# A change to a kernel

A Trainium2 kernel in raw Bass. Each change is traced through the code before it is run; then its result is given, and at the end why.

## The inputs

From the reference program:

~~~python
kernel_name = 'mk_audio_tower_d1_tok_audfeat512_r4_8bbcc0'
~~~

The reference program's inputs, by name, type and shape:

~~~text
x: float32 [8, 750, 128]
L0_tok_WQ: float32 [3, 128, 128]
L0_tok_WK: float32 [3, 128, 128]
L0_tok_WV: float32 [3, 128, 128]
L0_tok_BQ: float32 [128]
L0_tok_BK: float32 [128]
L0_tok_BV: float32 [128]
L0_attn_expand: float32 [128, 544]
L0_attn_project: float32 [256, 128]
L0_attn_position_bias_mult: float32 []
L0_ffn_router_w: float32 [64, 128]
L0_ffn_w1: float32 [512, 128]
L0_ffn_b1: float32 [512]
L0_ffn_w2: float32 [128, 512]
L0_ffn_b2: float32 [128]
~~~

## The kernel

This version passes the check below. Parts that the changes do not touch are left out, as marked.

~~~python
from contextlib import ExitStack
import concourse.bass as bass
from concourse import mybir
F32 = mybir.dt.float32
BF16 = mybir.dt.bfloat16
U32 = mybir.dt.uint32
ALU = mybir.AluOpType
ACT = mybir.ActivationFunctionType
AX = mybir.AxisListType
P = 128
B, LX = 8, 750
TAPS = 3
L = LX - TAPS + 1
NT = -(-L // P)
LP = NT * P
REST = L - (NT - 1) * P
HALF = L // 2
NH, DH = 8, 16
GH = 4
NG = NH // GH
KS = 6 * DH
KM = KS + 2
STEPS = NG * 2 * NT
LAG = 9
RING = 16
CONVS = 6
AHEAD = 6
TERMS = 6
QUARTERS = 2 * NG
QT = NT // 2
QL = QT * P
QW = (QL, L - QL)
BLOCKS = LP // 32
# ... lines 34 to 39 stand in the diff
    eng.wait_ge(sem, value)
def token_attention(nc, ctx, outputs_of, ahead, x, wq, wk, wv, bq, bk, bv):
    hall, out_n, o_done, spread_done, spread = outputs_of
    def sb(name, shape, dt):
        return ctx.enter_context(nc.sbuf_tensor(name, shape, dt))
    def psum(name, shape, dt):
        return ctx.enter_context(nc.psum_tensor(name, shape, dt))
    def sem(name):
        return ctx.enter_context(nc.semaphore(name))
    w_sb = {n: sb("w_" + n, [P, TAPS, P], F32) for n in "qkv"}
    b_col = {n: sb("b_" + n, [P, 1], F32) for n in "qk"}
# ... lines 51 to 55 left out
    xT = sb("xT", [P, 2, LX + 2], F32)
    qk_z = sb("qk_z", [P, 2, L], F32)
    qk_e = sb("qk_e", [P, 2, L], F32)
    parts = {n: sb("parts_" + n, [P, 3, LP], BF16) for n in "qk"}
    q_rep = sb("q_rep", [KM, 2, 2, NH, QL], BF16)
    k_rep = sb("k_rep", [KM, 2, NH, LP], BF16)
# ... lines 62 to 64 left out
    probs = sb("probs", [P, RING, QL], F32)
    out_r = sb("out_r", [P, 2, QL], F32)
    inv_sum = sb("inv_sum", [P, 2, QL // 32], F32)
# ... lines 68 to 75 left out
    loaded = {n: sem("a_loaded_" + n) for n in "qkv"}
    ident_steps = sem("a_ident_steps")
    ident_set = sem("a_ident_set")
    ones_set = sem("a_ones_set")
    v_padded = sem("a_v_padded")
    padded = sem("a_padded")
    x_loaded = [sem(f"a_x_loaded{u}") for u in range(2)]
    p_exp = sem("p_exp")
    p_neg = sem("p_neg")
    p_hi = sem("p_hi")
    p_res = sem("p_res")
    p_mid = sem("p_mid")
    p_split = sem("p_split")
    conv_full = sem("a_conv_full")
    z_copied = sem("a_z_copied")
# ... lines 91 to 96 left out
    qk_split = sem("a_qk_split")
    v_ready = sem("a_v_ready")
    q_rep_done = [sem(f"a_q_rep_done{u}") for u in range(2)]
    k_rep_done = [sem(f"a_k_rep_done{g}") for g in range(NG)]
# ... lines 101 to 112 left out
    o_inv = sem("c_o_inv")
    block = ctx.enter_context(nc.Block())
    PADDED = 5
    def passed(n, which):
        return 4 * n - 2 + ("q", "k", "v0", "v1").index(which) + 1
    def bank_of(n, i):
        if n == 0:
# ... lines 120 to 125 stand in the diff
    def replicate_k(eng, n, g, t):
        eng.dma_start(k_rep[DH * t:DH * (t + 1), n % 2, GH * g:GH * (g + 1), :],
                      parts["k"][GH * DH * g:GH * DH * (g + 1), K_PART[t], :]).then_inc(k_rep_done[g], 16)
    def probs_step(it, s):
        cb, cs = (it, s - LAG) if s >= LAG else (it - 1, s + STEPS - LAG)
        return (cb, cs) if 0 <= cb < B else None
    def pair_slot(n):
        return ps_a[:, n // 2 % 3 * 2:n // 2 % 3 * 2 + 2, :]
    @block.sync
    def _(sp):
        def load_x(n):
# ... lines 137 to 160 stand in the diff
            replicate_k(sp, 0, 1, t)
        def replicate_all_q(n):
            sp.wait_ge(qk_split, 2 * (n - 1) + 1)
            for u in range(2):
                if n > 1:
                    sp.wait_ge(p_ready, (n - 2) * 96 + 72 + 24 * u)
                for t in range(TERMS):
                    replicate_q(sp, n, u, t)
        def replicate_all_k(n):
            sp.wait_ge(qk_split, 2 * (n - 1) + 2)
            for g in range(NG):
                for t in range(TERMS):
                    replicate_k(sp, n, g, t)
        def maxima_rows(mb, k):
            g, u = k // 2, k % 2
            sp.wait_ge(mx_copied, mb * QUARTERS + k + 1)
            sp.dma_start(q_rep[KS:KM, mb % 2, u, GH * g:GH * g + GH, :], max_T[:, :]).then_inc(mx_rows, 16)
        for it in range(B):
# ... lines 179 to 181 left out
            if it == B - 1:
                ahead["load"](sp)
# ... lines 184 to 189 left out
            if n + 1 < B:
                sp.wait_ge(conv_full, CONVS * it + CONVS)
                load_x(n + 1)
# ... lines 193 to 198 left out
        spread(sp, B - 1, 0)
    @block.gpsimd
    def _(pool):
        pool.memset(ident[:, :], 0.0).then_inc(ident_steps, 1)
        pool.wait_ge(ident_steps, 1)
        pool.affine_select(out=ident[:, :], in_=ident[:, :], compare_op=ALU.not_equal, fill=1.0, base=0,
                           pattern=[[-1, P]], channel_multiplier=1).then_inc(ident_steps, 1)
# ... lines 206 to 215 stand in the diff
            t = {"q": qk_e[:, 0, :], "k": qk_e[:, 1, :], "v0": v_e[:, 0:4 * P], "v1": v_e[:, 4 * P:NT * P]}[which]
            pool.wait_ge(z_exped, passed(n, which))
            pool.tensor_scalar(t, t, 1.0, -1.0, ALU.min, ALU.add).then_inc(z_negd, 1)
        def residue(n, w):
            i = "qk".index(w)
            pool.wait_ge(part_1, 2 * (n - 1) + i + 1)
            pool.tensor_tensor(qk_e[:, i, :], qk_z[:, i, :], parts[w][:, 0, 0:L], ALU.subtract).then_inc(qk_resid, 1)
        def third_part(n, w):
# ... lines 224 to 236 stand in the diff
            if u == 0 and cb > 0:
                pool.wait_ge(spread_done[i // 2], SPREAD * cb)
# ... lines 239 to 245 stand in the diff
        for it in range(B):
# ... lines 247 to 257 stand in the diff
            if n < B:
                residue(n, "k")
                negative(n, "v0")
                third_part(n, "k")
                if it == 0:
                    ones_rows(1)
                negative(n, "v1")
            if it == 0:
                ahead["distances"](pool)
            if it == B - 1:
                ahead["constants"](pool)
            weigh_outputs(it, 0)
            if it > 1:
                ahead["scales"](pool, it - 2, plain_wait)
            weigh_outputs(it, 1)
        ahead["second_norm"](pool, 0, plain_wait)
        ahead["residual"](pool, 0)
        ahead["scales"](pool, B - 2, plain_wait)
        weigh_outputs(B - 1, 2)
        for i in range(4):
            ahead["middle_first"](pool, i)
# ... lines 279 to 307 stand in the diff
            act.wait_ge(z_copied, CONVS * n + 5 + r)
            if n > 0:
                act.wait_ge(v_ready, 2 * (n - 1) + r + 1)
            act.activation(v_e[:, t], v_z[:, t], ACT.Exp).then_inc(z_exped, 1)
        def high_part(n, w):
            i = "qk".index(w)
            act.wait_ge(qk_elu, 2 * (n - 1) + i + 1)
            for done in (q_rep_done if w == "q" else k_rep_done):
                act.wait_ge(done, REP * n)
            act.copy(parts[w][:, 0, 0:L], qk_z[:, i, :]).then_inc(part_1, 1)
        def middle_part(n, w):
            i = "qk".index(w)
            act.wait_ge(qk_resid, 2 * (n - 1) + i + 1)
            act.copy(parts[w][:, 1, 0:L], qk_e[:, i, :]).then_inc(part_2, 1)
        def maxima_turned(mb, k):
            m = mb * QUARTERS + k
            act.wait_ge(mx_turned, m + 1)
            if m > 0:
                act.wait_ge(mx_rows, 16 * m)
# ... lines 327 to 352 stand in the diff
        for i in range(1, 4):
            first_exp(i)
# ... lines 355 to 365 stand in the diff
            if it in (1, B - 2):
                ahead["bias_exp"](act, it // (B - 2))
            for s in range(STEPS):
                c = probs_step(it, s)
                for j in range(GH):
                    if c and (it < B or j % 2 == 0):
                        cb, cs = c
                        n, kt, w = GH * cs + j, cs % NT, QW[cs // NT % 2]
                        act.wait_ge(st_full, cb * 96 + n + (2 if it == B else 1))
                        if j == 0 and (cb > 0 or cs >= 4):
                            act.wait_ge(pv_done, cb * STEPS + cs - 3)
                        if it == B:
                            act.activation(probs[0:rows(kt), n % RING:n % RING + 2, 0:w], pair_slot(n)[0:rows(kt), :, 0:w],
                                           ACT.Exp, scale=DH ** -0.5).then_inc(p_ready, 2)
                        else:
                            act.activation(probs[0:rows(kt), n % RING, 0:w], ps_a[0:rows(kt), 3 + n % 3, 0:w], ACT.Exp,
# ... lines 382 to 385 left out
    def _(dve):
        dve.memset(warm_in[:, :], 0.0625).then_inc(warm_set, 1)
        for n in "qk":
            dve.memset(parts[n][:, :, L:LP], 0.0).then_inc(padded, 1)
        dve.memset(neg_max[:, :, :], 0.0).then_inc(padded, 1)
        dve.memset(max_parts[:, :], 0.0).then_inc(padded, 1)
        dve.memset(v_hat[:, :, :, DH:32], 0.0).then_inc(padded, 1)
# ... lines 393 to 413 stand in the diff
            if n == 0 and r == 0:
                dve.wait_ge(loaded["v"], 32)
            dve.wait_ge(conv_full, CONVS * n + 5 + r)
            dve.tensor_tensor(v_z[:, t].rearrange("p (n d) -> p n d", d=P),
                              bank_of(n, 4 + r)[:, 0:nt * P].rearrange("p (n d) -> p n d", d=P),
                              bv_row[:, :].unsqueeze(1).broadcast_to([P, nt, P]), ALU.add).then_inc(z_copied, 1)
        def elu_qk(n, w):
            i = "qk".index(w)
            dve.wait_ge(z_negd, passed(n, w))
            dve.tensor_tensor(qk_z[:, i, :], qk_z[:, i, :], qk_e[:, i, :], ALU.max).then_inc(qk_elu, 1)
        def elu_v(n, r):
            t, nt = slice(4 * r * P, (4, NT)[r] * P), (4, 2)[r]
            dve.wait_ge(z_negd, passed(n, f"v{r}"))
            if n > 1:
                dve.wait_ge(pv_done, (n - 1) * STEPS)
            dve.tensor_tensor(v_hat[:, n % 2, 4 * r * NH:(4 * r + nt) * NH, 0:DH],
                              v_z[:, t].rearrange("p (n d) -> p n d", d=DH),
                              v_e[:, t].rearrange("p (n d) -> p n d", d=DH), ALU.max).then_inc(v_ready, 1)
        def outputs(cb, i):
            k = cb * 4 + i
            dve.wait_ge(pv_done, cb * STEPS + NT * i + NT)
            if k > 1:
                dve.wait_ge(o_done, k - 1)
            dve.transpose(out_r[:, k % 2, :], ps_pv[:, 0:QL]).then_inc(pv_copied, 1)
            dve.wait_ge(pv_copied, k + 1)
            dve.reciprocal(inv_sum[:, k % 2, :], out_r[:, k % 2, :].rearrange("p (b d) -> p b d", d=32)[:, :, DH]).then_inc(o_inv, 1)
        def maxima(mb, k):
# ... lines 441 to 448 left out
            dve.tensor_tensor(max_parts[:, w:2 * w], neg_both[:, :], max_parts[:, 0:w], ALU.subtract).then_inc(mx_split, 1)
# ... lines 450 to 455 left out
                dve.tensor_reduce(neg_max[0:rows(t), 0, col:col + 1], ps_a[0:rows(t), c, :], AX.X, ALU.max, negate=True).then_inc(sc_max, 1)
            else:
                dve.tensor_reduce(neg_max[0:rows(t), 1, col:col + QT + 1:QT],
                                  ps_a[0:rows(t), 2, 0:2 * (L - 512)].rearrange("p (a l) -> p a l", a=2),
                                  AX.X, ALU.max, negate=True).then_inc(sc_max, 1)
        def between(it, s, c):
            n, at = it + 1, (s, c)
# ... lines 463 to 492 stand in the diff
                ahead["statistics"](dve, it - 2, plain_wait, part)
            if it == 1 and at == (13, 0):
                ahead["bias_sigmoid"](dve, 0)
            if 2 <= it <= 5 and at in ((13, 0), (15, 0)):
                ahead["bias_sigmoid"](dve, 2 * it - 3 + s // 15)
        def last(s):
            if s == 0:
# ... lines 500 to 507 stand in the diff
                ahead["split_first"](dve, ps_misc, s - 6)
            if s in (8, 10):
                ahead["rest_first"](dve, (s - 8) // 2)
            if s in (1, 2, 3, 4):
                if s == 1:
                    for done in spread_done:
                        dve.wait_ge(done, SPREAD * (B - 1))
                ahead["statistics"](dve, B - 2, plain_wait, s - 1)
# ... lines 516 to 523 left out
        for it in range(B):
            for s in range(STEPS):
# ... lines 526 to 528 left out
        for s in range(STEPS):
            last(s)
    @block.tensor
    def _(pe):
# ... lines 533 to 538 left out
        def scores_T(it, cb, cs, j):
            g, qh, kt = cs // 12, cs % 12 // NT, cs % NT
            n, h = GH * cs + j, GH * g + j
            out = ps_a[:, 3 + n % 3, :]
            if it == B:
                out = pair_slot(n)[:, j % 2, :]
                if j % 2 == 0 and n < GH * (STEPS - LAG) + 4:
                    pe.wait_ge(sc_max, it * 72)
                if j % 2 == 0 and n > GH * (STEPS - LAG):
                    pe.wait_ge(p_ready, cb * 96 + n - 4)
            elif cb > 0 or n >= 3:
                pe.wait_ge(p_ready, cb * 96 + n - 2)
            else:
                pe.wait_ge(z_copied, (4, 5, CONVS + 2)[n])
            if cb < 2 and n == 0:
                pe.wait_ge(ones_set, cb + 1)
                pe.wait_ge(v_padded, 1)
            if kt == 0 and j == 0:
                pe.wait_ge(mx_rows, 16 * (cb * QUARTERS + cs // NT + 1))
            pe.matmul(out[0:rows(kt), 0:QW[qh]], k_rep[0:KM, cb % 2, h, kt * P:kt * P + rows(kt)],
                      q_rep[0:KM, cb % 2, qh, h, 0:QW[qh]], start=True, stop=True).then_inc(st_full, 1)
        def scores(it, s, c):
            g, t, j = s // 12, s % 12 // 2, s % 2 * 2
            if s > 0 or it > 0:
                pe.wait_ge(sc_max, it * 72 + 3 * s + c - 2)
            else:
                pe.wait_ge(z_copied, c + 1)
            if s % 12 == 0 and c == 0:
                pe.wait_ge(k_rep_done[g], REP * (it + 1))
            if s in (0, 2 * QT) and c == 0:
                pe.wait_ge(q_rep_done[t // QT], REP * (it + 1))
            for i in range(2) if c == 2 else (c,):
                h = GH * g + j + i
                out = ps_a[0:rows(t), 2, (L - 512) * i:(L - 512) * (i + 1)] if c == 2 else ps_a[0:rows(t), c, :]
                last = pe.matmul(out, q_rep[0:KS, it % 2, t // QT, h, t % QT * P:t % QT * P + rows(t)],
                                 k_rep[0:KS, it % 2, h, 512:L] if c == 2 else k_rep[0:KS, it % 2, h, 0:512], start=True, stop=True)
            last.then_inc(sc_full, 1)
        def apply(cb, cs):
            g, kt, w = cs // 12, cs % NT, QW[cs // NT % 2]
            pe.wait_ge(p_ready, cb * 96 + GH * cs + GH)
            if cs == 0:
                pe.wait_ge(v_ready, cb * 2 + 2)
            if kt == 0 and (cb > 0 or cs > 0):
                pe.wait_ge(pv_copied, cb * 4 + cs // NT)
            elif kt == 0:
                pe.wait_ge(z_copied, CONVS)
            for j in range(GH):
                n = GH * cs + j
                last = pe.matmul(ps_pv[32 * j:32 * j + 32, 0:w], v_hat[0:rows(kt), cb % 2, kt * NH + GH * g + j, :],
# ... lines 588 to 601 stand in the diff
        def conv_v(n, t):
            r = t // 4
            if t == 0 and n == 0:
                pe.wait_ge(loaded["v"], 32)
            if t % 4 == 0 and n > 0:
                take(z_copied, CONVS * n + 5 + r)
            for tap in range(TAPS):
                last = pe.matmul(bank_of(n, 4 + r)[0:rows(t), (t % 4) * P:(t % 4 + 1) * P],
                                 xT[:, n % 2, tap + t * P:tap + t * P + rows(t)],
                                 w_sb["v"][:, tap, :], start=(tap == 0), stop=(tap == TAPS - 1))
            if t in (3, NT - 1):
                last.then_inc(conv_full, 1)
# ... lines 614 to 618 left out
        def chunk(it, s):
            n = it + 1
            if n < B:
                if s < 6:
                    conv_tap(n, 2 + s // 3, s % 3)
                elif s < 12:
                    conv_v(n, s - 6)
            if n + 1 < B and s >= STEPS - AHEAD:
                conv_tap(n + 1, (s - 18) // 3, s % 3)
            if it == B and s in (3, 4):
                ahead["turn_first"](pe, take, s - 3)
            if it == B and s in (5, 6, 7, 8):
                ahead["qk_first"](pe, take, s - 5)
        pe.wait_ge(warm_set, 1)
        for _ in range(9):
# ... lines 634 to 640 stand in the diff
            for tap in range(TAPS):
                conv_tap(1, i, tap)
        pe.wait_ge(ident_set, 1)
        pe.wait_ge(padded, PADDED)
        def turn(it, s):
            if s == 0 and it > 0:
                turn_maxima(it - 1, 3)
# ... lines 648 to 687 stand in the diff
                scores_T(B, *c, 1)
            apply_group(B, s)
            turn(B, s)
            if c:
                scores_T(B, *c, 2)
# ... lines 693 to 700 stand in the diff
E2 = 256
NE, CAP = 64, 128
FFN = 512
NF = FFN // P
EPS = 1e-5
PIECES = 8
NEG = -1e30
def gated_ahead(nc, ctx, hall, expand, project, pos_mult, router_T, w1_T, b1, w2_T, b2):
# ... lines 709 to 731 left out
    take_out = sb("take_out", [KS, 2, 2], F32)
# ... lines 733 to 741 left out
    part_a = sb("part_a", [KS, 2, L], BF16)
    left_a = sb("left_a", [KS, 2, L], F32)
    part_b = sb("part_b", [KS, 2, L], BF16)
    qk_rep = sb("qk_rep", [KM, 2, LP], BF16)
    loaded = sem("g_loaded")
# ... lines 747 to 762 left out
    def load(sp):
        for dst, src in ((expand_sb[:, :], expand), (project_sb[:, :, :], project.rearrange("(a p) n -> p a n", a=2)),
                         (router_sb[:, :], router_T), (w1_sb[:, :], w1_T), (w2_sb[:, :, :], w2_T.rearrange("(f p) n -> p f n", f=NF)),
                         (b1_col[:, :], b1), (b2_row[:, :], bass.AP(tensor=b2.tensor, offset=0, ap=[[0, P], [1, P]]))):
            sp.dma_start(dst, src).then_inc(loaded, 16)
    def load_mult(sp):
        sp.dma_start(mult_col[:, :], bass.AP(tensor=pos_mult.tensor, offset=0, ap=[[0, P], [1, 1]])).then_inc(mult_loaded, 16)
    def distances(pool):
        count = [0]
        def step(ins):
            count[0] += 1
            ins.then_inc(dist_made, 1)
# ... lines 775 to 782 left out
    def constants(pool):
        count = [0]
        def step(ins):
            count[0] += 1
            ins.then_inc(made, 1)
# ... lines 788 to 808 left out
        step(pool.memset(qk_rep[KS:KM, 1, :], 1.0))
        assert count[0] == N_MADE
    def bias_exp(act, k):
# ... lines 812 to 815 left out
        act.activation(bias_fac[:, :], bias_fac[:, :], ACT.Exp).then_inc(biased, 1)
    def bias_sigmoid(dve, k):
# ... lines 818 to 820 left out
        else:
            cols = slice(L * (k - 1) // PIECES, L * k // PIECES)
            dve.reciprocal(bias_fac[:, cols], bias_fac[:, cols]).then_inc(biased, 1)
    def repeat_weights(dve):
        dve.wait_ge(loaded, 16 * 7)
        for j in range(2):
            dve.tensor_copy(qk_w[:, j, :, :], expand_sb[:, QK * j:QK * j + QK].unsqueeze(1).broadcast_to([P, 6, QK])).then_inc(by_term, 1)
    def statistics(dve, n, wait_apart, part=None):
        for t in range(NT):
            if part in (None, t // 2):
                dve.bn_stats(st2[:, t, :], hall[:, bass.ds(n * LP + t * P, P)]).then_inc(S["x_stat"], 1)
        if part in (None, 3):
# ... lines 833 to 838 left out
    def scales(pool, n, wait_apart):
        def step(k, ins):
            ins.then_inc(S["x_pool"], 1)
# ... lines 842 to 878 left out
    def qk_first(pe, take, i):
# ... lines 880 to 884 left out
        pe.matmul(bank[0:KS, 0:HALF], qk_w[:, j, :, :].rearrange("p a c -> p (a c)"), nx2T[:, h * HALF:(h + 1) * HALF],
                  start=True, stop=True).then_inc(first_qk, 1)
    def split_first(dve, bank, i):
        j, cols = i // 2, slice(HALF * (i % 2), HALF * (i % 2) + HALF)
# ... lines 889 to 891 left out
        dve.tensor_copy(part_a[:, j, cols], bank[0:KS, 0:HALF]).then_inc(first_high, 1)
        dve.wait_ge(first_high, i + 1)
        dve.scalar_tensor_tensor(left_a[:, j, cols], part_a[:, j, cols], take_out[:, j, 0:1], bank[0:KS, 0:HALF],
                                 ALU.mult, ALU.add).then_inc(first_left, 1)
    def middle_first(pool, i):
        j, cols = i // 2, slice(HALF * (i % 2), HALF * (i % 2) + HALF)
        pool.wait_ge(first_left, i + 1)
        pool.tensor_copy(part_b[:, j, cols], left_a[:, j, cols]).then_inc(first_middle, 1)
    def rest_first(dve, j):
        dve.wait_ge(first_middle, 2 * j + 2)
        dve.scalar_tensor_tensor(qk_rep[0:KS, j, 0:L], part_b[:, j, :], take_out[:, j, 1:2], left_a[:, j, :],
# ... lines 903 to 906 left out
    return dict(
# ... lines 908 to 913 left out
        nx2=nx2, hn=hn, loaded=loaded, made=made, S=S, N_MADE=N_MADE, load=load, load_mult=load_mult, distances=distances,
# ... lines 915 to 919 left out
def order_of(it):
# ... lines 921 to 924 left out
    scores = [("scores", t, 1 if P * (t + 1) <= 512 else 2) for t in range(NT)]
    scores_T = [("scores_T", k, 1 if L - P * k <= 512 else 2) for k in range(NT)]
    add(y, it, ("local", 0, 2), ("values", 0, 2), ("values", 1, 1), *scores[0:3], ("local", 1, 2))
# ... lines 928 to 930 left out
    add(y, it, *scores[3:NT])
# ... lines 932 to 934 left out
    add(y, it, scores_T[0])
    add(z, it - 1, ("ranks", 0, 1))
    add(y, it, *scores_T[1:3])
    add(z, it - 1, ("ffn2", 0, 1))
    add(y, it, *scores_T[3:5])
    add(x, it + 1, ("qk", 0, 2))
    add(y, it, scores_T[5])
    add(x, it + 1, ("qk", 1, 2))
# ... lines 943 to 946 left out
def places():
    at, bank = {}, 0
    for it in range(-1, B + 2):
        for name, unit, i, banks in order_of(it):
            if bank + banks > 8:
                bank = 0
            at[name, unit, i] = (bank, banks)
            bank = (bank + banks) % 8
    return at
AT = places()
def gated_units(nc, ctx, G, outputs_of, out):
    hall, _, _, spread_done, spread = outputs_of
# ... lines 959 to 967 left out
    nx2, hn, loaded, made = (G[n] for n in "nx2 hn loaded made".split())
# ... lines 969 to 971 left out
    gel_l = sb("gel_l", [P, 2, HALF], F32)
# ... lines 973 to 1025 left out
    def halves(name, n, i=0):
        return pair(name, n, i)[:, :, 0:HALF]
# ... lines 1028 to 1030 left out
    def _(sp):
        def rows_of_max(n):
            sp.wait_ge(S["y_maxT"], n + 1)
            sp.dma_start(qk_rep[KS:KM, 0, :], nmax_T[:, :]).then_inc(S["y_rows"], 16)
# ... lines 1035 to 1045 left out
        for it in range(B + 1):
# ... lines 1047 to 1055 left out
    def _(pool):
# ... lines 1057 to 1061 left out
        def differences(n):
# ... lines 1063 to 1066 left out
            pool.tensor_tensor(lg_d[:, :, 0:NE], lg[:, :, :], top[:, :, 0:1].broadcast_to([P, NT, NE]),
                               ALU.subtract).then_inc(S["z_d"], 1)
            pool.tensor_tensor(lg_d[:, :, NE:NE + 1], top[:, :, 1:2], top[:, :, 0:1], ALU.subtract).then_inc(S["z_d"], 1)
# ... lines 1070 to 1088 left out
        for it in range(-1, B + 2):
# ... lines 1090 to 1106 left out
    def _(act):
        act.wait_ge(loaded, 16 * 7)
        act.wait_ge(setup, N_SETUP)
        def normalise_3(n):
            act.wait_ge(S["z_nmr"], n + 1)
            for t in range(NT // 2):
                last = act.activation(nx3[:, t, :], h2[:, n % 2, t, :], ACT.Identity,
                                      scale=rs["zr"][:, t:t + 1], bias=rs["znmr"][:, t:t + 1])
            last.then_inc(S["z_nx3_act"], 1)
        def local(n, j):
# ... lines 1117 to 1119 left out
            act.activation(gel_l[:, j, :], pair("local", n, j)[:, 1, 0:HALF], ACT.Gelu).then_inc(S["x_gel_l"], 1)
# ... lines 1121 to 1127 left out
        def turned_3(n):
            act.wait_ge(S["z_turned"], n + 1)
            act.copy(nx3T[:, :], flat("turn3", n)[:, 0:LP]).then_inc(S["z_nx3T"], 1)
        def hidden(n, f):
# ... lines 1132 to 1134 left out
            if (n, f) == (B - 1, NF - 1):
                for h in range(2):
                    act.activation(hid[:, f, HALF * h:HALF * h + HALF], pair("ffn1", n, f)[:, h, 0:HALF], ACT.Gelu,
                                   bias=b1_col[:, f:f + 1]).then_inc(S["z_hid"], 1)
            else:
                act.activation(in_two(hid[:, f, 0:L]), halves("ffn1", n, f), ACT.Gelu, bias=b1_col[:, f:f + 1]).then_inc(S["z_hid"], 1)
        def turned_max(n):
# ... lines 1142 to 1144 left out
            act.copy(nmax_T[:, :], flat("turn_max", n)[0:2 * NT, 0:P // 2].bitcast(BF16)).then_inc(S["y_maxT"], 1)
        def turned_2(n):
            act.wait_ge(S["x_turned"], n + 1)
            act.copy(nx2T[:, :], flat("turn2", n)[:, 0:LP]).then_inc(S["x_nx2T"], 1)
        def exponential(n, k):
            w = L - P * k
            act.wait_ge(S["y_st"], n * NT + k + 1)
            act.activation(p_raw[0:rows(k), p_off[k]:p_off[k] + w], flat("scores_T", n, k)[0:rows(k), 0:w], ACT.Exp,
                           scale=QK ** -0.5).then_inc(S["y_raw"], 1)
        def router_exp(n):
# ... lines 1155 to 1157 left out
            act.activation(lg_e[:, :, :], lg_d[:, :, :], ACT.Exp).then_inc(S["z_e"], 1)
        def high(n, j):
            act.wait_ge(S["x_qk"], n * 2 + j - 1)
            act.copy(in_two(part_a[:, j, :]), halves("qk", n, j)[0:KS]).then_inc(S["x_part_a"], 1)
        def middle(n, j):
            act.wait_ge(S["x_left"], n * 2 + j - 1)
            act.copy(part_b[:, j, :], left_a[:, j, :]).then_inc(S["x_part_b"], 1)
        def turned_att(n):
            act.wait_ge(S["y_turned"], n + 1)
            act.copy(attT[:, :], flat("turn_att", n)[:, 0:LP]).then_inc(S["y_attT"], 1)
        for it in range(-1, B + 1):
# ... lines 1169 to 1188 left out
            if y or z:
                act.activation(table[:, 1:2], table[:, 0:1], ACT.Exp)
# ... lines 1191 to 1206 left out
    def _(dve):
# ... lines 1208 to 1244 left out
        def places_kept(n):
            dve.wait_ge(S["z_rank"], n * 3 + 1)
            for j, onehot in enumerate((is_1, is_2)):
# ... lines 1248 to 1278 left out
            dve.tensor_reduce(nmax[0:rows(t), t:t + 1], flat("scores", n, t)[0:rows(t), 0:min(P * (t + 1), L)],
                              AX.X, ALU.max, negate=True).then_inc(S["y_max"], 1)
        def maxima(n):
# ... lines 1282 to 1284 left out
            dve.tensor_tensor(nmax_parts[:, NT:2 * NT], nmax[:, :], nmax_parts[:, 0:NT], ALU.subtract).then_inc(S["y_split"], 1)
# ... lines 1286 to 1341 left out
            dve.scalar_tensor_tensor(in_two(left_a[:, j, :]), in_two(part_a[:, j, :]), take_out[:, j, 0:1], halves("qk", n, j)[0:KS],
                                     ALU.mult, ALU.add).then_inc(S["x_left"], 1)
# ... lines 1344 to 1363 left out
        for it in range(-1, B + 2):
# ... lines 1365 to 1421 left out
    def _(pe):
        pe.wait_ge(loaded, 16 * 7)
# ... lines 1424 to 1435 left out
        def turn(o, src):
            for t in range(NT):
                last = pe.transpose(o[:, t * P:(t + 1) * P], src[:, t, :], ident[:, :])
            return last
        def turn_2(n):
            o = take("turn2", n, 0, "x_nx2T", n + 1)
            pe.wait_ge(S["x_nx2"], n + 1)
            turn(o, nx2).then_inc(S["x_turned"], 1)
        def qk(n, j):
# ... lines 1445 to 1467 left out
        def scores(n, t):
            o = take("scores", n, t, "y_max", n * NT + t + 1)
            if t == 0:
                pe.wait_ge(S["x_rep"], n * 2 + 2)
            if n == 0 and t == 0:
                pe.wait_ge(setup, N_SETUP)
            w = min(P * (t + 1), L)
            for a, b in pieces(0, w):
                diag = b == w
                last = pe.matmul(o[0:rows(t), a:b], qk_rep[0:KS, 0, t * P:t * P + rows(t)], qk_rep[0:KS, 1, a:b],
                                 start=True, stop=not diag)
                if diag:
                    last = pe.matmul(o[0:rows(t), t * P:w], ident_bf[0:rows(t), 0:rows(t)], mask_q[0:rows(t), 0:rows(t)],
                                     start=False, stop=True)
            last.then_inc(S["y_sc"], 1)
# ... lines 1483 to 1486 left out
        def scores_T(n, k):
            o = take("scores_T", n, k, "y_raw", n * NT + k + 1)
            if k == 0:
                pe.wait_ge(S["y_rows"], n * 16 + 16)
            w = L - P * k
            for a, b in pieces(0, w):
                diag = a == 0
                last = pe.matmul(o[0:rows(k), a:b], qk_rep[0:KM, 1, k * P:k * P + rows(k)], qk_rep[0:KM, 0, k * P + a:k * P + b],
                                 start=True, stop=not diag)
                if diag:
                    last = pe.matmul(o[0:rows(k), 0:rows(k)], ident_bf[0:rows(k), 0:rows(k)], mask_k[0:rows(k), 0:rows(k)],
                                     start=False, stop=True)
            last.then_inc(S["y_st"], 1)
# ... lines 1500 to 1510 left out
        def turn_att(n):
            o = take("turn_att", n, 0, "y_attT", n + 1)
            pe.wait_ge(S["y_norm"], n + 1)
            turn(o, att).then_inc(S["y_turned"], 1)
# ... lines 1515 to 1524 left out
        def turn_3(n):
# ... lines 1526 to 1531 left out
            turn(o, nx3).then_inc(S["z_turned"], 1)
# ... lines 1533 to 1567 left out
        for it in range(-1, B + 2):
# ... lines 1569 to 1619 left out
def build(nc, x, wq, wk, wv, bq, bk, bv, expand, project, pos_mult, router_T, w1_T, b1, w2_T, b2, out):
    with ExitStack() as whole:
        hall = whole.enter_context(nc.sbuf_tensor("hall", [P, B * LP], F32))
        out_n = whole.enter_context(nc.sbuf_tensor("out_n", [P, NG, BLOCKS, DH], F32))
        o_done = whole.enter_context(nc.semaphore("c_o_done"))
        spread_done = [whole.enter_context(nc.semaphore(f"h_spread_done{g}")) for g in range(NG)]
        def spread(sp, cb, g):
            sp.wait_ge(o_done, cb * 4 + 2 * g + 2)
# ... lines 1628 to 1633 left out
        ahead = gated_ahead(nc, whole, hall, expand, project, pos_mult, router_T, w1_T, b1, w2_T, b2)
# ... lines 1635 to 1666 left out
~~~

## The check

Each version is built for the chip and then run in the instruction-level simulator with its race detector on. The run must end, and the outputs must be finite and agree with the reference within bounds. A version can fail by a data race, a semaphore race, a deadlock, NaN or inf, wrong values, a read of memory that it has not written, or a refusal by the build. The simulator fills memory that was never written with NaN and refuses most reads of bytes that still belong to an earlier tile.

## Change 1, to the kernel above

~~~diff
--- before.py
+++ after.py
@@ -34,6 +34,7 @@
 SPREAD = 16 * GH * (P // 32)
 Q_PART = (0, 0, 0, 1, 1, 2)
 K_PART = (0, 1, 2, 0, 1, 0)
+FIRST = (("k", 0), ("k", 1), ("q", 0), ("q", 1))
 def rows(t):
     return P if t < NT - 1 else REST
 def plain_wait(eng, sem, value):
@@ -120,6 +121,9 @@
             return ps_a[:, i, :] if i < 5 else ps_pv
         return ps_a[:, 5, :] if (n, i) == (1, 1) else ps_misc
     REP = TERMS * 16
+    def first_piece(i):
+        w, u = FIRST[i]
+        return w, slice(QL * u, QL * u + QW[u]), QW[u]
     def replicate_q(eng, n, u, t):
         eng.dma_start(q_rep[DH * t:DH * (t + 1), n % 2, u, :, :],
                       parts["q"][:, Q_PART[t], QL * u:QL * (u + 1)]).then_inc(q_rep_done[u], 16)
@@ -137,24 +141,23 @@
             sp.dma_start(xT[:, n % 2, 0:LX], x[n, :, :]).then_inc(x_loaded[n % 2], 16)
         def load_w(n, w):
             sp.dma_start(w_sb[n][:, :, :], w).then_inc(loaded[n], 16)
+        load_x(0)
+        sp.dma_start(b_col["k"][:, :], bk.rearrange("(c o) -> c o", o=1)).then_inc(loaded["k"], 16)
         load_w("q", wq)
-        load_x(0)
         sp.dma_start(b_col["q"][:, :], bq.rearrange("(c o) -> c o", o=1)).then_inc(loaded["q"], 16)
-        ahead["load_mult"](sp)
-        load_w("k", wk)
-        sp.dma_start(b_col["k"][:, :], bk.rearrange("(c o) -> c o", o=1)).then_inc(loaded["k"], 16)
         load_w("v", wv)
         sp.dma_start(bv_row[:, :], bass.AP(tensor=bv.tensor, offset=0, ap=[[0, P], [1, P]])).then_inc(loaded["v"], 16)
         load_x(1)
+        ahead["load_mult"](sp)
         sp.wait_ge(padded, PADDED)
+        for t, j in sorted(enumerate(K_PART), key=lambda tj: tj[1]):
+            sp.wait_ge((p_hi, p_mid, p_split)[j], 2)
+            replicate_k(sp, 0, 0, t)
         for t, j in sorted(enumerate(Q_PART), key=lambda tj: tj[1]):
-            sp.wait_ge((p_hi, p_mid, p_split)[j], 2)
+            sp.wait_ge((p_hi, p_mid, p_split)[j], 3)
             replicate_q(sp, 0, 0, t)
-        for t, j in sorted(enumerate(K_PART), key=lambda tj: tj[1]):
-            if j > 0:
-                sp.wait_ge((p_hi, p_mid, p_split)[j], 4)
-                replicate_k(sp, 0, 0, t)
-        sp.wait_ge(k_rep_done[0], REP)
+        sp.wait_ge(q_rep_done[0], REP)
+        sp.wait_ge(p_split, 4)
         for t in range(TERMS):
             replicate_q(sp, 0, 1, t)
         for t in range(TERMS):
@@ -206,10 +209,14 @@
         pool.wait_ge(ident_steps, 2)
         pool.tensor_copy(ident_bf[:, :], ident[:, :]).then_inc(ident_set, 1)
         pool.wait_ge(ident_set, 1)
+        def ones_rows(i):
+            pool.memset(k_rep[KS:KM, i, :, :], 1.0).then_inc(ones_set, 1)
+            pool.wait_ge(ones_set, i + 1)
         def first_third(i):
-            w, cols = i // 2, slice(HALF * (i % 2), HALF * (i % 2) + HALF)
+            w, cols, _ = first_piece(i)
             pool.wait_ge(p_mid, i + 1)
-            pool.tensor_tensor(parts["qk"[w]][:, 2, cols], qk_e[:, w, cols], parts["qk"[w]][:, 1, cols], ALU.subtract).then_inc(p_split, 1)
+            pool.tensor_tensor(parts[w][:, 2, cols], qk_e[:, "qk".index(w), cols], parts[w][:, 1, cols], ALU.subtract).then_inc(p_split, 1)
+        ones_rows(0)
         for i in range(4):
             first_third(i)
         def negative(n, which):
@@ -224,13 +231,6 @@
             i = "qk".index(w)
             pool.wait_ge(part_2, 2 * (n - 1) + i + 1)
             pool.tensor_tensor(parts[w][:, 2, 0:L], qk_e[:, i, :], parts[w][:, 1, 0:L], ALU.subtract).then_inc(qk_split, 1)
-        def ones_rows(i):
-            if i == 0:
-                pool.wait_ge(p_split, 4)
-            else:
-                pool.wait_ge(qk_split, 2)
-            pool.memset(k_rep[KS:KM, i, :, :], 1.0).then_inc(ones_set, 1)
-            pool.wait_ge(ones_set, i + 1)
         def weigh_outputs(cb, i):
             k, u = cb * 4 + i, i % 2
             pool.wait_ge(o_inv, k + 1)
@@ -239,7 +239,6 @@
             nb = QL // 32
             pool.tensor_tensor(out_n[:, i // 2, nb * u:nb * u + nb, :], out_r[:, k % 2, :].rearrange("p (b d) -> p b d", d=32)[:, :, 0:DH],
                                inv_sum[:, k % 2, :].unsqueeze(2).broadcast_to([P, nb, DH]), ALU.mult).then_inc(o_done, 1)
-        ones_rows(0)
         ahead["start_scales"](pool)
         negative(0, "v0")
         negative(0, "v1")
@@ -247,11 +246,14 @@
             n = it + 1
             if n < B:
                 negative(n, "q")
-            if it > 0:
+            if it == 0:
+                negative(n, "k")
+            else:
                 weigh_outputs(it - 1, 2)
             if n < B:
                 residue(n, "q")
-                negative(n, "k")
+                if it > 0:
+                    negative(n, "k")
                 third_part(n, "q")
             if it > 0:
                 weigh_outputs(it - 1, 3)
@@ -279,29 +281,34 @@
         weigh_outputs(B - 1, 3)
     @block.scalar
     def _(act):
+        act.dma_start(w_sb["k"][:, :, :], wk).then_inc(loaded["k"], 16)
         act.wait_ge(ident_set, 1)
         act.activation(warm[:, :], ident[:, 0:1], ACT.Exp)
         def first_exp(i):
-            w, cols = i // 2, slice(HALF * (i % 2), HALF * (i % 2) + HALF)
+            w, cols, width = first_piece(i)
             if i % 2 == 0:
-                act.wait_ge(loaded["qk"[w]], 32)
+                act.wait_ge(loaded[w], 32)
             act.wait_ge(conv_full, i + 1)
-            act.activation(qk_e[:, w, cols], bank_of(0, i)[:, 0:HALF], ACT.Exp, bias=b_col["qk"[w]][:, 0:1]).then_inc(p_exp, 1)
+            act.activation(qk_e[:, "qk".index(w), cols], bank_of(0, i)[:, 0:width], ACT.Exp, bias=b_col[w][:, 0:1]).then_inc(p_exp, 1)
         def first_high(i):
-            w, cols = i // 2, slice(HALF * (i % 2), HALF * (i % 2) + HALF)
+            w, cols, _ = first_piece(i)
             act.wait_ge(z_copied, i + 1)
-            act.copy(parts["qk"[w]][:, 0, cols], qk_z[:, w, cols]).then_inc(p_hi, 1)
+            act.copy(parts[w][:, 0, cols], qk_z[:, "qk".index(w), cols]).then_inc(p_hi, 1)
         def first_middle(i):
-            w, cols = i // 2, slice(HALF * (i % 2), HALF * (i % 2) + HALF)
+            w, cols, _ = first_piece(i)
             act.wait_ge(p_res, i + 1)
-            act.copy(parts["qk"[w]][:, 1, cols], qk_e[:, w, cols]).then_inc(p_mid, 1)
+            act.copy(parts[w][:, 1, cols], qk_e[:, "qk".index(w), cols]).then_inc(p_mid, 1)
+        def first_copy_k(u):
+            cols = slice(HALF * u, HALF * u + HALF)
+            act.wait_ge(conv_full, CONVS + 3 + u)
+            act.activation(qk_z[:, 1, cols], bank_of(1, 2 + u)[:, 0:HALF], ACT.Identity, bias=b_col["k"][:, 0:1]).then_inc(z_copied, 1)
         def exp_qk(n, w):
             i = "qk".index(w)
             act.wait_ge(z_copied, CONVS * n + 2 * i + 2)
             if n > 1:
                 act.wait_ge(qk_split, 2 * (n - 2) + i + 1)
             else:
-                act.wait_ge(p_split, 2 * i + 2)
+                act.wait_ge(p_split, 4 - 2 * i)
             act.activation(qk_e[:, i, :], qk_z[:, i, :], ACT.Exp).then_inc(z_exped, 1)
         def exp_v(n, r):
             t = slice(4 * r * P, (4, NT)[r] * P)
@@ -327,26 +334,28 @@
             act.copy(max_T[:, :], ps_misc[0:2 * GH * QT, 0:P // 2].bitcast(BF16)).then_inc(mx_copied, 1)
         def after_exp(it, s, j):
             n, at = it + 1, (s, j)
-            if at == (0, 2) and it > 0:
+            if at == (0, 3) and it > 0:
                 maxima_turned(it - 1, 3)
-            if at in ((6, 2), (12, 2), (18, 2)) and it < B:
+            if at in ((6, 3), (13, 0), (18, 3)) and it < B:
                 maxima_turned(it, s // 6 - 1)
             if n < B:
-                if at == (2, 0):
+                if at == (0, 1):
                     exp_qk(n, "q")
+                if at == ((5, 1) if it > 0 else (9, 3)):
+                    high_part(n, "q")
+                if it == 0 and at in ((3, 0), (6, 1)):
+                    first_copy_k(s // 6)
                 if at == (6, 0):
-                    high_part(n, "q")
-                if at == (7, 0):
                     exp_qk(n, "k")
-                if at == (8, 1):
+                if at == ((8, 1) if it > 0 else (11, 1)):
                     middle_part(n, "q")
-                if at == (10, 0):
+                if at == ((11, 0) if it > 0 else (12, 1)):
                     high_part(n, "k")
-                if at == (12, 0):
+                if at == ((12, 2) if it > 0 else (14, 0)):
                     middle_part(n, "k")
-                if at == (11, 0):
+                if at == (12, 2):
                     exp_v(n, 0)
-                if at == (12, 1):
+                if at == (12, 2):
                     exp_v(n, 1)
         first_exp(0)
         first_high(0)
@@ -355,11 +364,6 @@
             first_middle(i - 1)
             first_high(i)
         first_middle(3)
-        act.wait_ge(padded, PADDED)
-        act.wait_ge(p_hi, 4)
-        for t, j in enumerate(K_PART):
-            if j == 0:
-                replicate_k(act, 0, 0, t)
         exp_v(0, 0)
         exp_v(0, 1)
         for it in range(B + 1):
@@ -393,21 +397,25 @@
         dve.wait_ge(padded, PADDED)
         dve.memset(v_hat[:, :, :, DH:DH + 1], 1.0).then_inc(v_padded, 1)
         def first_elu(i):
-            w, cols = i // 2, slice(HALF * (i % 2), HALF * (i % 2) + HALF)
+            w, cols, width = first_piece(i)
+            c = "qk".index(w)
             dve.wait_ge(p_exp, i + 1)
-            dve.tensor_scalar(qk_e[:, w, cols], qk_e[:, w, cols], 1.0, -1.0, ALU.min, ALU.add).then_inc(p_neg, 1)
+            dve.tensor_scalar(qk_e[:, c, cols], qk_e[:, c, cols], 1.0, -1.0, ALU.min, ALU.add).then_inc(p_neg, 1)
             dve.wait_ge(p_neg, i + 1)
-            dve.scalar_tensor_tensor(qk_z[:, w, cols], bank_of(0, i)[:, 0:HALF], b_col["qk"[w]][:, 0:1], qk_e[:, w, cols],
+            dve.scalar_tensor_tensor(qk_z[:, c, cols], bank_of(0, i)[:, 0:width], b_col[w][:, 0:1], qk_e[:, c, cols],
                                      ALU.add, ALU.max).then_inc(z_copied, 1)
         def first_residue(i):
-            w, cols = i // 2, slice(HALF * (i % 2), HALF * (i % 2) + HALF)
+            w, cols, _ = first_piece(i)
+            c = "qk".index(w)
             dve.wait_ge(p_hi, i + 1)
-            dve.tensor_tensor(qk_e[:, w, cols], qk_z[:, w, cols], parts["qk"[w]][:, 0, cols], ALU.subtract).then_inc(p_res, 1)
+            dve.tensor_tensor(qk_e[:, c, cols], qk_z[:, c, cols], parts[w][:, 0, cols], ALU.subtract).then_inc(p_res, 1)
         def copy_qk(n, i):
             w, cols = i // 2, slice(HALF * (i % 2), HALF * (i % 2) + HALF)
             dve.wait_ge(conv_full, CONVS * n + i + 1)
             if i % 2 == 0 and n > 1:
                 dve.wait_ge(qk_resid, 2 * (n - 2) + w + 1)
+            elif n == 1:
+                dve.wait_ge(p_res, 4)
             dve.tensor_scalar(qk_z[:, w, cols], bank_of(n, i)[:, 0:HALF], b_col["qk"[w]][:, 0:1], None, ALU.add).then_inc(z_copied, 1)
         def copy_v(n, r):
             t, nt = slice(4 * r * P, (4, NT)[r] * P), (4, 2)[r]
@@ -463,30 +471,32 @@
             if n < B:
                 if at == (0, 0):
                     copy_qk(n, 1)
-                if at in ((3, 1), (6, 1)):
+                if it > 0 and at in ((3, 1), (6, 0)):
                     copy_qk(n, 2 + (s - 3) // 3)
-                if at in ((10, 2), (12, 1)):
+                if at in ((11, 0), (12, 0)):
                     copy_v(n, (s - 10) // 2)
-                if at == (4, 1):
+                if it > 0 and at == (2, 2):
                     elu_qk(n, "q")
-                if at == (9, 1):
+                if it > 0 and at == (10, 0):
                     elu_qk(n, "k")
-                if at in ((19, 0), (21, 0)):
-                    elu_v(n, ((19, 0), (21, 0)).index(at))
+                if at in ((15, 2), (18, 0)):
+                    elu_v(n, ((15, 2), (18, 0)).index(at))
             if at == (21, 1) and n + 1 < B:
                 copy_qk(n + 1, 0)
-            if at == (0, 1) and it > 0:
+            if at == (1, 0) and it > 0:
                 maxima(it - 1, 3)
-            if at in ((6, 1), (12, 0), (18, 1)):
+            if at in ((6, 0), (12, 1), (18, 0)):
                 maxima(it, s // 6 - 1)
-            if at in ((17, 0), (23, 0), (4, 2), (11, 0)):
-                i = ((17, 0), (23, 0), (4, 2), (11, 0)).index(at)
+            if at in ((16, 0), (23, 1), (5, 1), (11, 0)):
+                i = ((16, 0), (23, 1), (5, 1), (11, 0)).index(at)
                 if i < 2 or it > 0:
                     outputs(it - i // 2, i)
-            if it == 0 and c == 1 and s in (2, 4):
-                elu_v(0, (s - 2) // 2)
-            if it > 1 and at in ((18, 0), (20, 0), (20, 2), (22, 1)):
-                part = ((18, 0), (20, 0), (20, 2), (22, 1)).index(at)
+            if it == 0 and at in ((9, 0), (10, 0)):
+                elu_v(0, s - 9)
+            if it == 0 and at in ((9, 2), (11, 1)):
+                elu_qk(n, "qk"[(s - 9) // 2])
+            if it > 1 and at in ((19, 0), (20, 0), (20, 1), (22, 0)):
+                part = ((19, 0), (20, 0), (20, 1), (22, 0)).index(at)
                 if part == 0:
                     for done in spread_done:
                         dve.wait_ge(done, SPREAD * (it - 1))
@@ -500,8 +510,8 @@
                 maxima(B - 1, 3)
                 ahead["repeat_weights"](dve)
                 ahead["normalise"](dve, 0)
-            if s in (5, 11):
-                outputs(B - 1, 2 + (5, 11).index(s))
+            if s in (4, 10):
+                outputs(B - 1, 2 + (4, 10).index(s))
             if s in (4, 5):
                 ahead["turned_first"](dve, ps_misc, s - 4)
             if s in (6, 7, 8, 9):
@@ -588,14 +598,22 @@
                                  probs[0:rows(kt), n % RING, 0:w], start=(kt == 0), stop=(kt == NT - 1), tile_position=(0, 32 * j))
             last.then_inc(pv_done, 1)
         def conv_tap(n, i, tap):
-            if tap == 0 and n > 0 and (n, i) != (1, 1):
+            if tap == 0 and (n, i) != (1, 1):
                 take(z_copied, CONVS * n + i + 1)
             if tap == 0 and i == 0:
                 pe.wait_ge(x_loaded[n % 2], 16 * (n // 2) + 16)
-            if tap == 0 and n == 0 and i % 2 == 0:
-                pe.wait_ge(loaded["qk"[i // 2]], 32)
             lo = tap + HALF * (i % 2)
             ins = pe.matmul(bank_of(n, i)[:, 0:HALF], w_sb["qk"[i // 2]][:, tap, :], xT[:, n % 2, lo:lo + HALF],
+                            start=(tap == 0), stop=(tap == TAPS - 1))
+            if tap == TAPS - 1:
+                ins.then_inc(conv_full, 1)
+        def first_conv(i, tap):
+            w, cols, width = first_piece(i)
+            if tap == 0 and i == 0:
+                pe.wait_ge(x_loaded[0], 16)
+            if tap == 0 and i % 2 == 0:
+                pe.wait_ge(loaded[w], 32)
+            ins = pe.matmul(bank_of(0, i)[:, 0:width], w_sb[w][:, tap, :], xT[:, 0, tap + cols.start:tap + cols.stop],
                             start=(tap == 0), stop=(tap == TAPS - 1))
             if tap == TAPS - 1:
                 ins.then_inc(conv_full, 1)
@@ -634,7 +652,7 @@
             pe.matmul(ps_pv[:, :], warm_in[:, 0:P], warm_in[:, :], start=True, stop=True)
         for i in range(4):
             for tap in range(TAPS):
-                conv_tap(0, i, tap)
+                first_conv(i, tap)
         for t in range(NT):
             conv_v(0, t)
         for i in range(2):
@@ -648,40 +666,51 @@
             if s in (6, 12, 18) and it < B:
                 turn_maxima(it, s // 6 - 1)
         def apply_group(it, s):
-            p = s - LAG - 2
+            p = s - LAG - 3
             cb, cs = (it, p) if p >= 0 else (it - 1, p + STEPS)
-            if 0 <= cb < B and cs % 2 == 1:
-                apply(cb, cs - 1)
-                apply(cb, cs)
-        def two_steps(it, s):
-            c = [probs_step(it, s + i) for i in range(2)]
+            if 0 <= cb < B and cs % 3 == 0:
+                for i in range(3):
+                    apply(cb, cs + i)
+        def three_steps(it, s):
+            c = [probs_step(it, s + i) for i in range(3)]
+            scores(it, s, 0)
             if c[0]:
                 scores_T(it, *c[0], 0)
-            scores(it, s, 0)
-            scores(it, s, 1)
             if c[0]:
                 scores_T(it, *c[0], 1)
+            scores(it, s, 1)
             if c[0]:
                 scores_T(it, *c[0], 2)
             scores(it, s, 2)
             apply_group(it, s)
-            turn(it, s)
             if c[0]:
                 scores_T(it, *c[0], 3)
             scores(it, s + 1, 0)
             if c[1]:
                 scores_T(it, *c[1], 0)
-            chunk(it, s)
+            turn(it, s)
             scores(it, s + 1, 1)
             if c[1]:
                 scores_T(it, *c[1], 1)
             scores(it, s + 1, 2)
             if c[1]:
                 scores_T(it, *c[1], 2)
+            chunk(it, s)
             if c[1]:
                 scores_T(it, *c[1], 3)
-            turn(it, s + 1)
+            scores(it, s + 2, 0)
+            if c[2]:
+                scores_T(it, *c[2], 0)
+            scores(it, s + 2, 1)
+            if c[2]:
+                scores_T(it, *c[2], 1)
+            scores(it, s + 2, 2)
+            if c[2]:
+                scores_T(it, *c[2], 2)
             chunk(it, s + 1)
+            if c[2]:
+                scores_T(it, *c[2], 3)
+            chunk(it, s + 2)
         def last_step(s, c):
             if c:
                 scores_T(B, *c, 0)
@@ -693,8 +722,8 @@
                 scores_T(B, *c, 3)
             chunk(B, s)
         for it in range(B):
-            for s in range(0, STEPS, 2):
-                two_steps(it, s)
+            for s in range(0, STEPS, 3):
+                three_steps(it, s)
         for s in range(STEPS):
             last_step(s, probs_step(B, s))
 QK = 16
~~~

### Trace

1. The hunks, in order.
 - Constants and helper: `FIRST` and `first_piece` set the order k0, k1, q0, q1 with widths QL=384 and L-QL=364.
 - Sync queue: loads reordered; k replicas wait for 2, q replicas for 3, then `q_rep_done[0]` and `p_split` 4.
 - Pool: `ones_rows` moved first; `first_third` re-indexed; in iteration 0, `negative(n,"k")` comes earlier.
 - Act: loads `w_sb["k"]`; `first_exp/high/middle` re-indexed; new `first_copy_k` reads batch 1's conv banks, writes `qk_z` and increments `z_copied`; `exp_qk` waits `4 - 2 * i`; the `after_exp` places move; act's own k replicas are dropped.
 - Vector: `first_elu` and `first_residue` re-indexed; `copy_qk` gains a `p_res` 4 wait; the `between` and `last` places move, with `copy_qk(n, 2..3)` only when `it > 0`.
 - Tensor: `first_conv` added; `conv_tap` conditions changed; groups of three steps replace groups of two.

2. Widths. `first_piece(1)` is columns 384:748, width 364; `first_piece(0)` is 0:384, width 384. `first_conv` reads `xT` columns tap+384 to tap+748, at most 750 of 752. Each output is at most 384 fp32, inside one bank of 512. These shapes close.

3. Are the first replicas fed? `replicate_k(sp, 0, 0, t)` reads all columns of a k part. Pieces 0 and 1 are k, so `sp.wait_ge(..., 2)` covers both, and columns 748:768 come under `padded`. `replicate_q(sp, 0, 0, t)` reads columns 0:384, which is piece 2, and the wait is 3. The second q half waits `p_split` 4, the last stage of piece 3. These close.

4. `loaded["k"]` gets 16 from the act queue and 16 from sync. Readers wait for 32, the sum of both complete transfers, so no partial value can satisfy them. Closed.

5. `exp_qk(1, w)` overwrites `qk_e[:, i, :]`. For q, i=0, it waits `p_split` 4; for k, i=1, it waits 2. q is pieces 2 and 3 and k is pieces 0 and 1, so the last readers of the old bytes (`first_third`) are covered.

6. Who raises `z_copied` now? Batch 0 owns 1..6: four `first_elu` and two `copy_v`. This agrees with `pe.wait_ge(z_copied, CONVS)` and with `(4, 5, CONVS + 2)[n]`. Batch 1 owns 7..12. The vector queue's `copy_qk(1, 0)` and `copy_qk(1, 1)`, the latter at (0,0), give 7 and 8. In iteration 0 the vector places (3,1) and (6,0) are disabled by `if it > 0`, so 9 and 10 must come from act's `first_copy_k(0)` and `first_copy_k(1)`. `copy_v(1, 0)` and `copy_v(1, 1)` at (11,0) and (12,0) give 11 and 12.

7. Could 8 and 9 arrive in either order? `first_copy_k(0)` waits `conv_full` 9, raised by the last tap of `conv_tap(1, 2)` in `chunk(0, 2)`. In `three_steps(0, 0)` that chunk follows `scores(0, 2, 2)`, whose wait is `sc_max` 3*2+2-2 = 6. The vector queue issues `copy_qk(1, 1)` at (0,0), well before its sixth maximum, and the Trainium skill describes that queue as strict FIFO. That pair is ordered.

8. Now act's order in iteration 0. The printed lines are:
 `if it == 0 and at in ((3, 0), (6, 1)): first_copy_k(s // 6)`
 `if at == (6, 0): exp_qk(n, "k")`
 At (3,0), s//6 = 0: wait `conv_full` 9, copy, `z_copied` becomes 9. At (6,0): `exp_qk(1, "k")` has i=1 and executes `act.wait_ge(z_copied, CONVS * n + 2 * i + 2)` = 6+2+2 = 10. At (6,1), s//6 = 1: `first_copy_k(1)` would raise `z_copied` to 10. The loop is `for j in range(GH)` inside `for s in range(STEPS)`, so (6,0) precedes (6,1). Act waits for an increment that stands later in its own queue. The call line of `after_exp` is among the omitted ones, but its j argument is that loop's index.

9. Can another increment lift `z_copied` from 9 to 10? The next source is vector's `copy_v(1, 0)` at (11,0), which waits `conv_full` 6+5 = 11. That value needs `conv_v(1, 3)` in `chunk(0, 9)`, and `conv_v(1, 0)` in chunk 6 first calls `take(z_copied, 11)` for `ps_misc`. The body of `take` is left out. Its use fits a wait on the previous holder of the bank. The previous holders are `conv_tap(1, 3)`, freed by `z_copied` 10, then `turn_maxima(0, 0)` at s=6, freed by `mx_copied` 1. `mx_copied` comes from act's `maxima_turned(0, 0)` at (6,3), behind the blocked wait. So tensor cannot get past the turn or chunk 6, `conv_full` stays at 10, and `copy_v(1, 0)` never issues.

10. Is the wait avoidable through the old path? Before the change, `exp_qk` k stood at (7,0) while vector supplied 9 and 10 from its own queue at (3,1) and (6,1), so act waited on a different engine. Later iterations keep that form: for `it > 0` vector copies at (3,1) and (6,0), and act's (6,0) wait is met across engines. Only iteration 0 is self-blocking.

11. The remaining places, briefly. `elu_qk(1,"q")` at (9,2) and `elu_qk(1,"k")` at (11,1) wait `z_negd`, which needs pool's `negative(1, "k")` after act's `z_exped`; this lies downstream of the blocked act. `apply_group` at s=12 handles steps 0 to 2 with p = 0, needing `p_ready` 12; the three steps' probabilities are issued at s = 9, 10, 11, so that grouping is consistent. The ring of 16 with `cs - 3` frees step by step; for cs=4 it needs `pv_done` 1, from the group at s=12, while act reaches cs=4 at s=13. None of these comes before step 8's stop.

12. Weighing. The re-indexed start and its replicas close. The fault met first is in iteration 0: act waits for `z_copied` 10 at (6,0), and only its own instruction at (6,1) can provide that count. It holds on every schedule, since it is program order on one queue. Sync, vector, pool and tensor would run dry behind it. The forecast is a deadlock.

Verdict before the run: it deadlocks (chance of passing: 4 in 100).

### Result

The version deadlocked.

~~~text
DeadlockException: Deadlock detected!
simulate(): machine quiescent with 24 timeline(s) still parked — deadlock:
  core 0 I-100: parked on SemWait { wait: SyncWait { sync_type: semaphore, id: 161, ant_name: Some("b_mx_copied"), wait_mode: sem_ge_imm, wait_value: Some(1), wait_reg: None }, receive_overhead_ns: 0 }
  core 0 I-1090: parked on SemWait { wait: SyncWait { sync_type: semaphore, id: 142, ant_name: Some("a_z_copied"), wait_mode: sem_ge_imm, wait_value: Some(10), wait_reg: None }, receive_overhead_ns: 4 }
  core 0 I-3140: parked on SemWait { wait: SyncWait { sync_type: semaphore, id: 155, ant_name: Some("b_sc_full"), wait_mode: sem_ge_imm, wait_value: Some(23), wait_reg: None }, receive_overhead_ns: 7 }
[cut]
~~~

## Trying a fix

Step 8 found this fault: `a_z_copied` 10 is its count, and `b_sc_full` 23 is vector at (7, 1), behind tensor's `turn(0, 6)`. The message is cut. In iteration 0, `exp_qk(1, "k")` must follow act's `first_copy_k(1)`; moving the reader keeps the copy's place.

~~~diff
--- before.py
+++ after.py
@@ -346,5 +346,5 @@
                 if it == 0 and at in ((3, 0), (6, 1)):
                     first_copy_k(s // 6)
-                if at == (6, 0):
+                if at == ((6, 0) if it > 0 else (6, 2)):
                     exp_qk(n, "k")
                 if at == ((8, 1) if it > 0 else (11, 1)):
~~~

At (6, 1) act waits only for `conv_full` 10, from `chunk(0, 5)`, so the copy raises `z_copied` to 10 before (6, 2) asks for it. The turn at step 6 and `maxima_turned(0, 0)` at (6, 3) can then follow, and `z_exped` keeps its order. The remaining risk is a second fault among the many moved places, above all where the left-out body of `take` or the order of the sync queue matters; the printed counts close. Chance of passing: 85 in 100.

The patched version failed with a data race.

~~~text
RaceCondition: Serialization hazard (Pool instruction with Q7 core 6 writing SBUF partitions 96-111 then Pool instruction with Q7 core 0 writing SBUF partitions 96-111): the earlier instruction is Pool instruction #23 and engine Pool is only synchronized with Pool instructions through #21 when the current instruction issues; two Q7 cores both reading, or both writing, the same 16 SBUF partitions at the same time can corrupt data and hang the Pool engine (seen on trn2 hardware). Make the Pool engine wait for the earlier instruction's completion before it issues the current one.
Earlier instruction:
I-669 :  PL TensorTensor wait:S[a_part_2]>=2 out=[dt.bfloat16@parts_k_set+1536:[[2304, 128], [1, 748]]] in=[dt.float32@qk_e_set+748:[[1496, 128], [1, 748]], dt.bfloat16@parts_k_set+768:[[2304, 128], [1, 748]]] op=AluOpType.subtract  update:S[a_qk_split]++1
Current instruction:
[cut]
~~~

### A second try, on top of the first

The deadlock is gone; a race that it hid now shows. The earlier instruction, I-669, waits `a_part_2` 2 and raises `a_qk_split`: it is `third_part(1, "k")`. The current one is cut, but the next printed Pool instruction is `ones_rows(1)`, a memset of `k_rep[KS:KM, 1, :, :]`. KS is 96, and cores count from the operand's start, so core 0 writes partitions 96 and 97 while core 6 may still write 96 to 111 of `parts["k"]`. Disjoint bytes do not help. The change set this off by dropping `pool.wait_ge(qk_split, 2)`, so Pool is synchronized only through #21. A repair that leaves the memset in its place has to await #23 before it; `qk_split` 2 is its completion. `ones_rows(0)` directly follows the wait for `ident_set` 1, so it can stay early.

~~~diff
--- before.py
+++ after.py
@@ -211,4 +211,6 @@
         pool.wait_ge(ident_set, 1)
         def ones_rows(i):
+            if i == 1:
+                pool.wait_ge(qk_split, 2)
             pool.memset(k_rep[KS:KM, i, :, :], 1.0).then_inc(ones_set, 1)
             pool.wait_ge(ones_set, i + 1)
~~~

`qk_split` rises once for q and once for k, both from Pool itself before this wait, so 2 is reached and covers #22 and #23 as well. No deadlock can come from it, since both increments stand earlier in the queue. The wait for `ones_set` still guards the instruction behind the memset. What remains open is a later race in the iterations that the run had not reached. Chance of passing: 84 in 100.

The patched version passed the check.

The last run confirms that both faults are gone for this check: the first run lost the deadlock with the moved reader, and the second passed with the Pool wait restored. The patched version was not run on a chip. It cures both and keeps the rest of the change: `exp_qk(1, "k")` issues two places later in iteration 0, and the memset of `ones_rows(1)` no longer overlaps `third_part(1, "k")`.

## Why change 1 failed

The first deciding rule comes from the code: a wait holds back everything behind it in its queue, so it cannot be met by an increment placed there. The Trainium skill's PSUM page calls the ScalarE queue strict FIFO, so a chip would hang too (not run). The old order was safe because vector supplied those counts to another queue.

The second rule is that program order does not order the Q7 cores of the Pool engine against each other. The Trainium skill's GPSIMD page says that consecutive Pool instructions are no barrier between cores, and the tool adds that two cores writing the same 16 partitions at once can corrupt data and hang the engine, as seen on trn2 hardware. Queue order alone is thus not enough even where the bytes are disjoint. Before the change, a wait on the completion of the preceding subtraction stood in front of the memset and protected these lines.

The trace in hindsight. Step 8 decided the first run. One side remark in step 11 is false: `elu_qk(1, "q")` waits for `passed(1, "q")` = 3, which pool's `negative(1, "q")` gives after the exponential at (0,1), so of the two only `elu_qk(1, "k")` needs `negative(1, "k")`. The forecast does not rest on it. Step 9 rests on the left-out bodies of `take` and `turn_maxima`, and step 8 on the unprinted call line of `after_exp`; the parked waits fit both. Step 1 noted that `ones_rows` moved first, but not that it lost `pool.wait_ge(p_split, 4)` and `pool.wait_ge(qk_split, 2)`. The second loss was a fault of its own, which the deadlock hid until the first try. The patched version restores that wait for `i == 1` and passes without the first. Its pass also bears out, in the simulator, that the re-indexed start of steps 2 to 5 and the moved places of step 11 close.

To carry over. When a semaphore increment moves from one engine to another, list the waits in the new engine's own queue that cannot be met without that increment, and check that it is issued before each of them, in the first iteration as well. When a wait is dropped on the Pool queue, check which Q7 cores the instructions on either side of it use, even where their bytes are disjoint.
